# A change to a kernel

A Trainium2 kernel in raw Bass. Each change is traced through the code before it is run; then its result is given, and at the end why.

## The inputs

From the reference program:

~~~python
kernel_name = 'mk_early_fusion_embed_d1_tok_img1024_r4_794f15'
~~~

The reference program's inputs, by name, type and shape:

~~~text
x: float32 [16, 3, 96, 96]
x_txt: int32 [16, 32]
L0_tok_W: float32 [256, 768]
L0_tok_b: float32 [256]
L0_txt_weight_l: float32 [32000, 128]
L0_txt_weight_r: float32 [128, 256]
L0_attn_W_q: float32 [256, 1024]
L0_attn_W_k: float32 [256, 1024]
L0_attn_W_v: float32 [256, 1024]
L0_attn_W_gate: float32 [256, 1024]
L0_attn_b_gate: float32 [1024]
L0_attn_W_o: float32 [1024, 256]
L0_ffn_Wg: float32 [256, 8]
L0_ffn_W1: float32 [8, 256, 512]
L0_ffn_b1: float32 [8, 512]
L0_ffn_W2: float32 [8, 512, 256]
L0_ffn_b2: float32 [8, 256]
~~~

## The kernel

This version passes the check below. Parts that the changes do not touch are left out, as marked.

~~~python
from contextlib import ExitStack
import numpy as np
import concourse.bass as bass
from concourse import mybir
F32 = mybir.dt.float32
F32R = mybir.dt.float32r
I32 = mybir.dt.int32
U32 = mybir.dt.uint32
ALU = mybir.AluOpType
ACT = mybir.ActivationFunctionType
AX_X = mybir.AxisListType.X
P = 128
B, NP, NT = 16, 36, 32
T = NP + NT
TOK = B * T
D, PD = 256, 768
KE = 128
VOCAB = 32000
H, DK = 16, 64
HP = H // 2
E, FH = 8, 512
DC, PC, FC = D // P, PD // P, FH // P
HALF = TOK // 2
GB = 4
G = B // GB
GT = GB * T
HB = B // 2
U_LIMIT = 1e25
LN_EPS = 1e-5
MATS = 4
GATE, KEY, QUERY, VALUE = range(MATS)
# ... lines 32 to 37 stand in the diff
        def sem(name):
            return ctx.enter_context(nc.semaphore(name))
        cursor = [16512]
        def sb(name, shape, dt=F32, at=None):
            c = cursor if at is None else at
            t = nc.alloc_sbuf_tensor_at(name, shape, dt, offset=c[0])
            c[0] += -(-int(np.prod(shape[1:])) * 4 // 32) * 32
            assert c[0] <= nc.sbuf_usable_end
            return t
        hT = sb("hT", [P, DC, TOK])
        xnhi = sb("xnhi", [P, DC, TOK], F32R)
        xnlo = sb("xnlo", [P, DC, TOK], F32R)
        oT = sb("oT", [P, HP, TOK])
        wo = sb("wo", [P, HP, D])
        causal = sb("causal", [P, 2, GT])
        causal_bits = sb("causal_bits", [P, 2, GT], U32)
        first = sb("first", [P, HALF])
        ident = sb("ident", [P, P])
# ... lines 56 to 61 stand in the diff
        ok_sum = sb("ok_sum", [1, 1], I32)
        wg = sb("wg", [P, DC, E])
# ... lines 64 to 69 stand in the diff
        topi = sb("topi", [P, RT, 8], U32)
        topf = sb("topf", [P, RT, 8])
        pick = sb("pick", [P, 2, RT, E])
        rs = sb("rs", [P, 4, RT])
# ... lines 74 to 78 left out
        idx_u = sb("idx_u", [P, G], U32)
        start = cursor[0]
        pt = sb("pt", [P, 2, PC, HB * NP])
        wtok = sb("wtok", [P, PC, D])
        gath = sb("gath", [P, G, KE])
        gT = sb("gT", [P, B * NT])
        wr = sb("wr", [P, D])
        over = [start]
# ... lines 87 to 89 left out
        e_g = sb("e_g", [P, TOK])
        u_g = sb("u_g", [P, TOK])
        U = sb("U", [P, TOK])
        A = sb("A", [P, TOK])
        qraw = sb("qraw", [P, TOK])
        kU = [sb(f"kU{i}", [P, TOK]) for i in range(2)]
# ... lines 96 to 100 left out
        wraw = [sb(f"wraw{i}", [P, WA + 1]) for i in range(2)]
        bneg = [sb(f"bneg{i}", [P, 1]) for i in range(2)]
        whi = [sb(f"whi{i}", [P, MATS, DC, P], F32R) for i in range(2)]
# ... lines 104 to 114 stand in the diff
        f1lo = [sb(f"f1lo{i}", [P, DC, FH], F32R, at=over) for i in range(2)]
        f2hi = [sb(f"f2hi{i}", [P, FC, D], F32R, at=over) for i in range(2)]
        f2lo = [sb(f"f2lo{i}", [P, FC, D], F32R, at=over) for i in range(2)]
        fbias = [sb(f"fbias{i}", [P, FC + DC], at=over) for i in range(2)]
        hf = [sb(f"hf{i}", [P, HALF], at=over) for i in range(2)]
# ... lines 120 to 125 stand in the diff
        gk = [sb(f"gk{i}", [P, TOK], at=over) for i in range(2)]
        gv = [sb(f"gv{i}", [P, TOK], at=over) for i in range(2)]
        head_sum = sb("head_sum", [P, P], at=over)
        assert over[0] <= pb_end
        assert cursor[0] <= nc.sbuf_usable_end, cursor[0]
        ps = ctx.enter_context(nc.psum_tensor("ps", [P, 8, 512], F32))
        def slot(k, n=GT):
            return ps[:, 2 * k:2 * k + 2, 0:n]
        def half(t, c, lead=()):
            return t[(slice(None),) + lead + (slice(c * HALF, (c + 1) * HALF),)].rearrange(
# ... lines 136 to 147 stand in the diff
        s_whi, s_wlo = sem("s_whi"), sem("s_wlo")
        s_proj, s_exp, s_u, s_scan, s_ku = sem("s_proj"), sem("s_exp"), sem("s_u"), sem("s_scan"), sem("s_ku")
        s_uok, s_qraw, s_a, s_qa = sem("s_uok"), sem("s_qraw"), sem("s_a"), sem("s_qa")
# ... lines 151 to 158 stand in the diff
        s_f1hi, s_f1lo, s_f2hi, s_f2lo = sem("s_f1hi"), sem("s_f1lo"), sem("s_f2hi"), sem("s_f2lo")
        s_w1mm, s_relu, s_h1hi, s_h1lo = sem("s_w1mm"), sem("s_relu"), sem("s_h1hi"), sem("s_h1lo")
        s_w2mm, s_comb, s_acc = sem("s_w2mm"), sem("s_comb"), sem("s_acc")
        s_out = sem("s_out")
        s_gw, s_gset, s_gproj, s_gread, s_gterm, s_gbc, s_gdone = (
            sem(n) for n in ("s_gw", "s_gset", "s_gproj", "s_gread", "s_gterm", "s_gbc", "s_gdone"))
        s_link, s_link2, s_first = sem("s_link"), sem("s_link2"), sem("s_first")
        block = ctx.enter_context(nc.Block())
        def early(n, count):
            return isinstance(n, int) and n < count
# ... lines 169 to 179 stand in the diff
                sp.dma_start(wraw[hp % 2][:], w_attn[hp]).then_inc(s_wload[hp % 2], 16)
                if hp == 1:
                    sp.dma_start(wo[:], w_o).then_inc(s_wo, 16)
                    sp.dma_start(wg[:], w_gate).then_inc(s_wg, 16)
            for e in range(2):
                sp.dma_start(fraw[e][:], w_ffn[e]).then_inc(s_fload[e], 16)
            sp.wait_ge(s_ok, 1)
            in_range = sp.value_load(ok_sum[0:1, 0:1], min_val=0, max_val=P)
            with sp.If(in_range < P):
                with sp.Fori(0, HP) as hp:
                    sp.wait_ge(s_gdone, hp + 1)
# ... lines 191 to 203 left out
            for c in range(2):
                sp.wait_ge(s_acc, 4 * (E - 1) + 2 * (c + 1))
                sp.dma_start(out[:, :, c * HALF:(c + 1) * HALF],
                             hT[:, :, c * HALF:(c + 1) * HALF]).then_inc(s_out, 16)
            sp.wait_ge(s_out, 32)
        def three(pe, outs, pairs):
            for n, dst in enumerate(outs):
                for i, (shi, slo, mhi, mlo) in enumerate(pairs):
                    pe.matmul(dst, slo, mhi[n], start=(i == 0), stop=False)
                    pe.matmul(dst, shi, mlo[n], start=False, stop=False)
                    last = pe.matmul(dst, shi, mhi[n], start=False, stop=(i == len(pairs) - 1))
# ... lines 215 to 279 stand in the diff
                    pe.wait_ge(s_v, 4 * hp + g)
                for b in range(GB):
                    t = slice((GB * g + b) * T, (GB * g + b + 1) * T)
                    dst = ps[0:T, 6, b * P:(b + 1) * P]
                    for m in range(DC):
                        pe.matmul(dst, xnlo[:, m, t], whi[par][:, VALUE, m, :], start=(m == 0), stop=False)
                        pe.matmul(dst, xnhi[:, m, t], wlo[par][:, VALUE, m, :], start=False, stop=False)
                        last = pe.matmul(dst, xnhi[:, m, t], whi[par][:, VALUE, m, :],
                                         start=False, stop=(m == DC - 1))
                last.then_inc(s_vmm, 1)
            def pair_scores(a, par, g):
# ... lines 291 to 293 left out
                for h in range(2):
                    rows = slice(DK * h, DK * (h + 1))
                    for b in range(GB):
                        t = slice((GB * g + b) * T, (GB * g + b + 1) * T)
                        last = pe.matmul(ps[0:T, 4 + h, b * T:(b + 1) * T], kU[par][rows, t], qA[par][rows, t],
                                         start=True, stop=True)
                last.then_inc(s_pmm, 1)
            def mix(a, par, g):
# ... lines 302 to 305 left out
                for b in range(GB):
                    for h in range(2):
                        last = pe.matmul(ps[DK * h:DK * (h + 1), 7, b * T:(b + 1) * T],
                                         vb[par][0:T, GB * g + b, DK * h:DK * (h + 1)],
                                         pb[g % 2][0:T, h, b * T:(b + 1) * T], start=True, stop=True)
                last.then_inc(s_omm, 1)
            def pair_step(hp, par):
                projections(hp, par)
                pair_scores(hp - 1, 1 - par, 0)
                for g in range(G):
                    values(hp, par, g)
# ... lines 317 to 324 stand in the diff
            pair_step(1, 1)
            with pe.Fori(2, HP, 2) as i:
                pair_step(i, 0)
                pair_step(i + 1, 1)
            pe.wait_ge(s_okcol, 1)
            pe.matmul(ps[0:1, 0, 0:1], ok_col[:, 0:1], ones[:, 0:1], start=True, stop=True).then_inc(s_okmm, 1)
# ... lines 331 to 333 left out
            def general():
                with pe.Fori(0, HP) as hp:
                    pe.wait_ge(s_gw, 16 * hp + 16)
                    pe.wait_ge(s_gdone, hp + 1)
                    for mat in range(MATS):
                        pe.wait_ge(s_gread, 4 * hp + mat + 1)
                        for c in range(2):
                            for j in range(2):
                                for m in range(DC):
                                    w = wraw[0][:, (mat * DC + m) * P:(mat * DC + m + 1) * P]
                                    last = pe.matmul(ps[:, 2 * c + j, 0:GT], w, half(gx, c, (m,))[:, j, :],
                                                     start=(m == 0), stop=(m == DC - 1))
                        last.then_inc(s_gproj, 1)
                    with pe.Fori(0, T) as d:
                        pe.wait_ge(s_gterm, T * hp + d + 1)
                        for c in range(2):
                            for j in range(2):
                                last = pe.matmul(ps[:, 2 * c + j, 0:GT], head_sum[:], half(gprod, c)[:, j, :],
                                                 start=True, stop=True)
                        last.then_inc(s_gbc, 1)
            pe.wait_ge(s_ok, 1)
# ... lines 355 to 385 stand in the diff
                for j in range(FC):
                    n = 8 * e + 4 * c + j
                    if not (early(e, 1) and c == 0 and j < 2):
                        pe.wait_ge(s_relu, n - 1)
                    pairs = [(f1hi[par][:, m, j * P:(j + 1) * P], f1lo[par][:, m, j * P:(j + 1) * P],
                              [half(xnhi, c, (m,))[:, i, :] for i in range(2)],
                              [half(xnlo, c, (m,))[:, i, :] for i in range(2)]) for m in range(DC)]
                    three(pe, [ps[:, 2 * (j % 2) + i, 0:GT] for i in range(2)], pairs).then_inc(s_w1mm, 1)
            def down(e, par, c):
                if c == 0:
                    pe.wait_ge(s_f2lo, e + 1)
                pe.wait_ge(s_h1lo, 8 * e + 4 * c + 4)
                for m in range(DC):
                    if not (early(e, 1) and c == 0):
                        pe.wait_ge(s_comb, 4 * e + 2 * c + m - 1)
                    pairs = [(f2hi[par][:, j, m * P:(m + 1) * P], f2lo[par][:, j, m * P:(m + 1) * P],
                              [banks(h1hi[:, c, j, :])[:, i, :] for i in range(2)],
                              [banks(h1lo[:, c, j, :])[:, i, :] for i in range(2)]) for j in range(FC)]
                    three(pe, [ps[:, 4 + 2 * m + i, 0:GT] for i in range(2)], pairs).then_inc(s_w2mm, 1)
            def expert_step(e, par):
# ... lines 406 to 414 stand in the diff
            last.then_inc(s_sctmm, 1)
            pe.wait_ge(s_sct, 1)
            expert_step(0, 0)
            with pe.Fori(1, E - 1, 2) as i:
                expert_step(i, 1)
                expert_step(i + 1, 0)
            for c in range(2):
# ... lines 422 to 476 stand in the diff
                    act.wait_ge(s_omm, 4 * hp - 4)
                act.activation(vb[par][0:T, GB * g:GB * (g + 1), :].rearrange("p b n -> p (b n)"), ps[0:T, 6, :], ACT.Copy).then_inc(s_v, 1)
            def evacuate_o(a, g):
# ... lines 480 to 497 stand in the diff
            with act.Fori(2, HP - 2, 2) as i:
                pair_step(i, 0, 8 * i + 16)
# ... lines 500 to 504 left out
            def general():
                with act.Fori(0, HP) as hp:
                    act.wait_ge(s_gw, 16 * hp + 16)
                    act.wait_ge(s_gdone, hp + 1)
                    act.activation(bneg[0][:], wraw[0][:, WA:WA + 1], ACT.Copy, scale=-1.0).then_inc(s_gset, 1)
                    act.wait_ge(s_gset, hp + 1)
                    act.wait_ge(s_gproj, 4 * hp + 1)
                    for c in range(2):
                        last = act.activation(half(ga, c), slot(c), ACT.Exp, bias=bneg[0][:], scale=-1.0)
                    last.then_inc(s_gread, 1)
            act.wait_ge(s_ok, 1)
# ... lines 516 to 524 stand in the diff
                    act.wait_ge(s_comb, 4 * e - 4)
                    act.wait_ge(s_w1mm, 8 * e - 8)
                act.activation(f1hi[par][:].rearrange("p a n -> p (a n)"), fraw[par][:, 0:WF], ACT.Copy).then_inc(s_f1hi, 1)
                if not early(e, 2):
                    act.wait_ge(s_w2mm, 4 * e - 4)
                act.activation(f2hi[par][:].rearrange("p a n -> p (a n)"), fraw[par][:, WF:2 * WF], ACT.Copy)
                act.activation(fbias[par][:], fraw[par][:, 2 * WF:FPACK], ACT.Copy).then_inc(s_f2hi, 1)
            def relu(e, par, c):
                act.wait_ge(s_f2hi, e + 1)
                for j in range(FC):
                    n = 8 * e + 4 * c + j
                    act.wait_ge(s_w1mm, n + 1)
                    if not (early(e, 1) and c == 0 and j < 2):
                        act.wait_ge(s_h1lo, n - 1)
                    act.activation(banks(hf[j % 2][:]), slot(j % 2), ACT.Relu, bias=fbias[par][:, j:j + 1]
                                   ).then_inc(s_relu, 1)
            def expert_step(e, par, fload):
# ... lines 542 to 552 stand in the diff
            expert_step(0, 0, 16)
            with act.Fori(1, E - 1, 2) as i:
# ... lines 555 to 557 left out
        def _(dve):
# ... lines 559 to 565 left out
            link(dve.tensor_scalar(idx_n[:], idx_f[:], 0.0, float(VOCAB), ALU.is_lt, ALU.mult))
            link(dve.tensor_tensor(idx_f[:], idx_f[:], idx_n[:], ALU.add))
            dve.tensor_scalar(idx_u[:], idx_f[:], 0.0, float(VOCAB - 1), ALU.max, ALU.min).then_inc(s_idx, 1)
# ... lines 569 to 605 stand in the diff
                    if not early(hp, 1):
                        dve.wait_ge(s_a, 4 * hp - 2 + 2 * c)
# ... lines 608 to 617 stand in the diff
            def invert(hp, g):
                if not early(hp, 1):
                    dve.wait_ge(s_qa, 2 * hp - 1 + g // 2)
                dve.reciprocal(A[:, g * GT:(g + 1) * GT], U[:, g * GT:(g + 1) * GT]).then_inc(s_a, 1)
            def mask(a, g):
# ... lines 623 to 625 left out
                dve.tensor_tensor(pb[g % 2][0:T].bitcast(U32), ps[0:T, 4:6, 0:GT].bitcast(U32), causal_bits[0:T],
                                  ALU.bitwise_and).then_inc(s_p, 1)
            def pair_step(hp, par):
                decay(hp, par)
# ... lines 630 to 636 stand in the diff
            decay(0, 0)
            for g in range(G):
# ... lines 639 to 643 left out
            dve.wait_ge(s_uok, HP + 1)
            dve.tensor_reduce(ok_col[:], u_ok[:], AX_X, ALU.min).then_inc(s_okcol, 1)
            dve.wait_ge(s_okmm, 1)
            dve.tensor_copy(ok_sum[:], ps[0:1, 0, 0:1]).then_inc(s_ok, 1)
# ... lines 648 to 650 left out
            def general():
# ... lines 652 to 661 left out
                with dve.Fori(0, HP) as hp:
# ... lines 663 to 672 left out
                    with dve.Fori(0, T, 2) as d:
                        for i in range(2):
# ... lines 675 to 680 left out
                            dve.wait_ge(s_gbc, T * hp + d + i + 1)
# ... lines 682 to 686 left out
                    dve.tensor_copy(oT[:, bass.ds(hp, 1), :], gsum[:].unsqueeze(1))
                    dve.drain().then_inc(s_gdone, 1)
            in_range = dve.value_load(ok_sum[0:1, 0:1], min_val=0, max_val=P)
# ... lines 690 to 707 stand in the diff
            link(dve.tensor_reduce(rs[:, 1, :], pr[:], AX_X, ALU.add))
            link(dve.reciprocal(rs[:, 1, :], rs[:, 1, :]))
            link(dve.tensor_tensor(pr[:], pr[:], wide(rs[:, 1, :]), ALU.mult))
            for r in range(RT):
                last = dve.max(top[:, r, :], pr[:, r, :])
            link(last)
            for r in range(RT):
                last = dve.max_index(topi[:, r, :], top[:, r, :], pr[:, r, :])
            link(last)
            link(dve.tensor_copy(topf[:], topi[:]))
            link(dve.tensor_tensor(rs[:, 2, :], top[:, :, 0], top[:, :, 1], ALU.add))
            link(dve.reciprocal(rs[:, 2, :], rs[:, 2, :]))
            for i in range(2):
# ... lines 721 to 736 stand in the diff
                    if not (early(e, 1) and c == 0):
                        dve.wait_ge(s_acc, 4 * e + 2 * c + m - 1)
                    dve.scalar_tensor_tensor(banks(ytmp[m][:]), slot(2 + m), fbias[par][:, FC + m:FC + m + 1],
                                             half(scb[par], c), ALU.add, ALU.mult).then_inc(s_comb, 1)
            def expert_step(e, par, scb_count):
                dve.wait_ge(s_scb[par], scb_count)
# ... lines 743 to 751 stand in the diff
                expert_step(i + 1, 0, 8 * i + 24)
            dve.wait_ge(s_scb[1], 16 * (E // 2))
            for c in range(2):
# ... lines 755 to 767 stand in the diff
            pool.memset(ones[:], 1.0).then_inc(s_const, 1)
# ... lines 769 to 774 stand in the diff
            pool.memset(causal[:], 1.0).then_inc(s_link2, 1)
            pool.wait_ge(s_link2, 1)
            pool.memset(first[:].rearrange("p (b t) -> p b t", t=T)[:, :, 0:1], 1.0)
            keep = causal[:].rearrange("p h (b t) -> p (h b) t", t=T)
            pool.affine_select(out=keep, in_=keep, compare_op=ALU.is_ge, fill=0.0, base=0,
                               pattern=[[0, 2 * GB], [1, T]], channel_multiplier=-1).then_inc(s_const, 1)
# ... lines 781 to 785 left out
            def scale_q(hp, par):
                for c in range(2):
# ... lines 788 to 791 left out
                    tok = slice(c * HALF, (c + 1) * HALF)
# ... lines 793 to 872 left out
~~~

## The check

Each version is built for the chip and then run in the instruction-level simulator with its race detector on. The run must end, and the outputs must be finite and agree with the reference within bounds. A version can fail by a data race, a semaphore race, a deadlock, NaN or inf, wrong values, a read of memory that it has not written, or a refusal by the build. The simulator fills memory that was never written with NaN and refuses most reads of bytes that still belong to an earlier tile. The race detector takes semaphore waits and drains, with what follows from them, as order. Queue order serves between TensorE's matmuls and transposes, except in the row-tile case below; on another engine it does not order a compute instruction's write after an earlier compute instruction's read, whatever the distance. It also counts as data races, when nothing orders them, two engines on one PSUM bank and 32-partition quadrant, reads included; two matmuls from different row tiles of one tiling mode into one bank and quadrant; and two Pool instructions in which different Q7 cores both read or both write the same 16 partitions, the cores being counted from each operand's start partition. A wait on an engine's compute instruction covers its earlier compute instructions. Most reads of SBUF or PSUM bytes last written under another tensor's name are refused, padding included.

## Change 1, to the kernel above

~~~diff
--- before.py
+++ after.py
@@ -32,6 +32,7 @@
 WA = MATS * DC * P
 WF = DC * FH
 FPACK = 2 * WF + FC + DC
+EP = 3
 RT = -(-TOK // P)
 def build(nc, x_idx, patches, w_tok, b_tok, w_l, w_r, w_attn, w_o, w_gate, w_ffn, out, scores_dram):
     with ExitStack() as ctx:
@@ -56,6 +57,7 @@
         mean_w = sb("mean_w", [P, P])
         ones = sb("ones", [P, 1])
         eps = sb("eps", [P, 1])
+        warm = sb("warm", [P, 1])
         btok = sb("btok", [P, DC])
         u_ok = sb("u_ok", [P, B])
         ok_col = sb("ok_col", [P, 1])
@@ -64,6 +66,7 @@
         wghi = sb("wghi", [P, DC, E], F32R)
         wglo = sb("wglo", [P, DC, E], F32R)
         iota_e = sb("iota_e", [P, RT, E])
+        lgT = sb("lgT", [E, TOK])
         lg = sb("lg", [P, RT, E])
         pr = sb("pr", [P, RT, E])
         top = sb("top", [P, RT, 8])
@@ -104,11 +107,6 @@
         wlo = [sb(f"wlo{i}", [P, MATS, DC, P], F32R) for i in range(2)]
         attn_end = cursor[0]
         over = [start]
-        xc = sb("xc", [P, 2, DC, HALF], at=over)
-        sq = sb("sq", [P, 2, DC, HALF], at=over)
-        std = sb("std", [P, 2, HALF], at=over)
-        rstd = sb("rstd", [P, 2, HALF], at=over)
-        over = [start]
         h1hi = sb("h1hi", [P, 2, FC, HALF], F32R, at=over)
         h1lo = sb("h1lo", [P, 2, FC, HALF], F32R, at=over)
         f1hi = [sb(f"f1hi{i}", [P, DC, FH], F32R, at=over) for i in range(2)]
@@ -120,6 +118,8 @@
         ytmp = [sb(f"ytmp{i}", [P, HALF], at=over) for i in range(2)]
         scb = [sb(f"scb{i}", [P, TOK], at=over) for i in range(2)]
         cursor[0] = max(cursor[0], over[0])
+        xc = sb("xc", [P, 2, DC, HALF])
+        std = sb("std", [P, 2, HALF])
         over = [start]
         gx = sb("gx", [P, DC, TOK], at=over)
         gq, ga, gsum, gprod = (sb(n, [P, TOK], at=over) for n in ("gq", "ga", "gsum", "gprod"))
@@ -136,12 +136,16 @@
                 "p (j n) -> p j n", j=2)
         def banks(t):
             return t.rearrange("p (j n) -> p j n", j=2)
+        def squares(c):
+            return oT[:, DC * c:DC * (c + 1), 0:HALF]
+        def rstd(c):
+            return oT[:, 2 * DC + c, 0:HALF]
         s_idx_in, s_idx, s_gath = sem("s_idx_in"), sem("s_idx"), sem("s_gath")
-        s_pt = [sem("s_pt0"), sem("s_pt1")]
-        s_wtok, s_wr, s_wo, s_wg = sem("s_wtok"), sem("s_wr"), sem("s_wo"), sem("s_wg")
+        s_emb_in = [sem(f"s_emb_in{i}") for i in range(EP + 1)]
+        s_wr, s_wo, s_wg = sem("s_wr"), sem("s_wo"), sem("s_wg")
         s_const = sem("s_const")
-        s_gt_mm, s_gt, s_emb_mm, s_emb = sem("s_gt_mm"), sem("s_gt"), sem("s_emb_mm"), sem("s_emb")
-        s_txt = sem("s_txt")
+        s_gt_mm, s_gt = sem("s_gt_mm"), sem("s_gt")
+        s_patch_mm, s_text_mm, s_emb, s_txt = sem("s_patch_mm"), sem("s_text_mm"), sem("s_emb"), sem("s_txt")
         s_mean, s_xc, s_sq, s_var, s_std = sem("s_mean"), sem("s_xc"), sem("s_sq"), sem("s_var"), sem("s_std")
         s_rstd, s_xn, s_xnhi, s_xnlo = sem("s_rstd"), sem("s_xn"), sem("s_xnhi"), sem("s_xnlo")
         s_wload = [sem("s_wload0"), sem("s_wload1")]
@@ -151,8 +155,8 @@
         s_vmm, s_v, s_pmm, s_p, s_omm, s_o = (sem(n) for n in ("s_vmm", "s_v", "s_pmm", "s_p", "s_omm", "s_o"))
         s_okcol, s_okmm, s_ok, s_way = sem("s_okcol"), sem("s_okmm"), sem("s_ok"), sem("s_way")
         s_womm, s_h2 = sem("s_womm"), sem("s_h2")
-        s_wgs, s_lgmm, s_prob, s_exps, s_sc, s_sctmm, s_sct = (
-            sem(n) for n in ("s_wgs", "s_lgmm", "s_prob", "s_exps", "s_sc", "s_sctmm", "s_sct"))
+        s_wgs, s_lgmm, s_lgt, s_lgtok, s_prob, s_exps, s_sc, s_sctmm, s_sct = (
+            sem(n) for n in ("s_wgs", "s_lgmm", "s_lgt", "s_lgtok", "s_prob", "s_exps", "s_sc", "s_sctmm", "s_sct"))
         s_scd = sem("s_scd")
         s_scb = [sem("s_scb0"), sem("s_scb1")]
         s_fload = [sem("s_fload0"), sem("s_fload1")]
@@ -169,11 +173,14 @@
         @block.sync
         def _(sp):
             sp.dma_start(idx_i[:], x_idx).then_inc(s_idx_in, 16)
-            sp.dma_start(wtok[:], w_tok).then_inc(s_wtok, 16)
-            for c in range(2):
-                sp.dma_start(pt[:, c], patches[c]).then_inc(s_pt[c], 16)
-            sp.dma_start(wr[:], w_r).then_inc(s_wr, 16)
-            sp.dma_start(btok[:], b_tok).then_inc(s_wr, 16)
+            for i in range(EP):
+                k = slice(i * PC // EP, (i + 1) * PC // EP)
+                sp.dma_start(wtok[:, k], w_tok[:, k]).then_inc(s_emb_in[i], 16)
+                sp.dma_start(pt[:, 0, k], patches[0, :, k]).then_inc(s_emb_in[i], 16)
+                if i == 0:
+                    sp.dma_start(wr[:], w_r).then_inc(s_wr, 16)
+                    sp.dma_start(btok[:], b_tok).then_inc(s_wr, 16)
+            sp.dma_start(pt[:, 1], patches[1]).then_inc(s_emb_in[EP], 16)
             for hp in range(HP):
                 if hp >= 2:
                     sp.wait_ge(s_wlo, hp - 1)
@@ -215,65 +222,69 @@
             return last
         @block.tensor
         def _(pe):
-            pe.wait_ge(s_wtok, 16)
-            for c in range(2):
-                pe.wait_ge(s_pt[c], 16)
-                for m in range(DC):
-                    for k in range(PC):
+            def embed_patches(c):
+                for k in range(PC):
+                    if c == 0 and k % (PC // EP) == 0:
+                        pe.wait_ge(s_emb_in[k // (PC // EP)], 32)
+                    if c == 1 and k == 0:
+                        pe.wait_ge(s_emb_in[EP], 16)
+                    for m in range(DC):
                         last = pe.matmul(ps[:, 4 * c + m, 0:HB * NP], wtok[:, k, m * P:(m + 1) * P],
                                          pt[:, c, k, :], start=(k == 0), stop=(k == PC - 1))
-                    last.then_inc(s_emb_mm, 1)
-            pe.wait_ge(s_const, 5)
-            for g in range(G):
-                pe.wait_ge(s_gath, 16 * (g + 1))
-                last = pe.transpose(ps[:, 7, g * P:(g + 1) * P], gath[:, g, :], ident[:])
-            last.then_inc(s_gt_mm, 1)
-            pe.wait_ge(s_gt, 1)
-            pe.wait_ge(s_wr, 32)
-            for c in range(2):
+                last.then_inc(s_patch_mm, 1)
+            def embed_text(c):
+                if c == 0:
+                    pe.wait_ge(s_const, 5)
+                    pe.wait_ge(s_gath, 16 * G)
+                    for g in range(G):
+                        last = pe.transpose(ps[:, 7, g * P:(g + 1) * P], gath[:, g, :], ident[:])
+                    last.then_inc(s_gt_mm, 1)
+                    pe.wait_ge(s_gt, 1)
+                    pe.wait_ge(s_wr, 32)
                 for m in range(DC):
-                    pe.matmul(ps[:, 4 * c + 2 + m, 0:HB * NT], wr[:, m * P:(m + 1) * P],
-                              gT[:, c * HB * NT:(c + 1) * HB * NT], start=True, stop=True
-                              ).then_inc(s_emb_mm, 1)
-            def stats(k):
-                for c in range(2):
-                    n = 2 * k + c
-                    if k == 0:
-                        pe.wait_ge(s_emb, 2 * (c + 1))
-                        pe.wait_ge(s_txt, 2 * (c + 1))
-                    else:
-                        pe.wait_ge(s_h2, 2 * (c + 1))
-                    for j in range(2):
-                        for m in range(DC):
-                            last = pe.matmul(ps[:, 4 * c + j, 0:GT], mean_w[:], half(hT, c, (m,))[:, j, :],
-                                             start=(m == 0), stop=(m == DC - 1))
-                    last.then_inc(s_mean, 1)
-                    if c == 1:
-                        variance(k, 0)
-                variance(k, 1)
+                    last = pe.matmul(ps[:, 4 * c + 2 + m, 0:HB * NT], wr[:, m * P:(m + 1) * P],
+                                     gT[:, c * HB * NT:(c + 1) * HB * NT], start=True, stop=True)
+                last.then_inc(s_text_mm, 1)
+            def mean(k, c):
+                if k == 0:
+                    pe.wait_ge(s_emb, c + 1)
+                    pe.wait_ge(s_txt, c + 1)
+                else:
+                    pe.wait_ge(s_h2, 2 * (c + 1))
+                for j in range(2):
+                    for m in range(DC):
+                        last = pe.matmul(ps[:, 4 * c + j, 0:GT], mean_w[:], half(hT, c, (m,))[:, j, :],
+                                         start=(m == 0), stop=(m == DC - 1))
+                last.then_inc(s_mean, 1)
             def variance(k, c):
                 pe.wait_ge(s_sq, 2 * k + c + 1)
                 for j in range(2):
                     for m in range(DC):
-                        last = pe.matmul(ps[:, 4 * c + 2 + j, 0:GT], mean_w[:], banks(sq[:, c, m, :])[:, j, :],
+                        last = pe.matmul(ps[:, 4 * c + j, 0:GT], mean_w[:], banks(squares(c)[:, m, :])[:, j, :],
                                          start=(m == 0), stop=(m == DC - 1))
                 last.then_inc(s_var, 1)
             def project(hp, par, mat, c):
+                k = (c + (mat == KEY)) % 2
                 pairs = [(whi[par][:, mat, m, :], wlo[par][:, mat, m, :],
                           [half(xnhi, c, (m,))[:, j, :] for j in range(2)],
                           [half(xnlo, c, (m,))[:, j, :] for j in range(2)]) for m in range(DC)]
-                three(pe, [ps[:, 2 * c + j, 0:GT] for j in range(2)], pairs).then_inc(s_proj, 1)
+                three(pe, [ps[:, 2 * k + j, 0:GT] for j in range(2)], pairs).then_inc(s_proj, 1)
             def projections(hp, par):
                 pe.wait_ge(s_wlo, hp + 1)
                 for c in range(2):
-                    if not early(hp, 1):
-                        pe.wait_ge(s_qraw, 2 * hp - 1 + c)
+                    if early(hp, 1):
+                        pe.wait_ge(s_xnlo, c + 1)
+                    if c == 0 and not early(hp, 1):
+                        pe.wait_ge(s_qraw, 2 * hp - 1)
+                    if c == 1:
+                        pe.wait_ge(s_ku, 2 * hp + 1)
                     project(hp, par, GATE, c)
-                for c in range(2):
+                    if c == 0 and not early(hp, 1):
+                        pe.wait_ge(s_qraw, 2 * hp)
+                    if c == 1:
+                        pe.wait_ge(s_qraw, 2 * hp + 1)
+                    project(hp, par, KEY, c)
                     pe.wait_ge(s_exp, 2 * hp + 1 + c)
-                    project(hp, par, KEY, c)
-                for c in range(2):
-                    pe.wait_ge(s_ku, 2 * hp + 1 + c)
                     project(hp, par, QUERY, c)
             def values(hp, par, g):
                 if not (early(hp, 1) and g == 0):
@@ -317,8 +328,14 @@
                     if g + 1 < G:
                         pair_scores(hp - 1, 1 - par, g + 1)
                     mix(hp - 1, 1 - par, g)
-            stats(0)
-            pe.wait_ge(s_xnlo, 2)
+            embed_patches(0)
+            embed_text(0)
+            mean(0, 0)
+            embed_patches(1)
+            embed_text(1)
+            variance(0, 0)
+            mean(0, 1)
+            variance(0, 1)
             projections(0, 0)
             for g in range(G):
                 values(0, 0, g)
@@ -355,31 +372,44 @@
             in_range = pe.value_load(ok_sum[0:1, 0:1], min_val=0, max_val=P)
             with pe.If(in_range < P):
                 general()
+            def out_projection(c, m, js=(0, 1)):
+                for j in js:
+                    for a in range(HP):
+                        last = pe.matmul(ps[:, 4 * c + 2 * m + j, 0:GT], wo[:, a, m * P:(m + 1) * P],
+                                         half(oT, c, (a,))[:, j, :], start=(a == 0), stop=(a == HP - 1))
+                if js[-1] == 1:
+                    last.then_inc(s_womm, 1)
             pe.wait_ge(s_wo, 16)
-            for c in range(2):
-                pe.wait_ge(s_o, 4 * HP - 2 + 2 * c)
-                if c == 0:
-                    pe.wait_ge(s_way, 1)
-                for m in range(DC):
-                    if c == 1 and m == 0:
-                        pe.wait_ge(s_p, 4 * HP)
+            pe.wait_ge(s_o, 4 * HP - 2)
+            pe.wait_ge(s_way, 1)
+            out_projection(0, 0)
+            out_projection(0, 1)
+            pe.wait_ge(s_o, 4 * HP)
+            pe.wait_ge(s_p, 4 * HP)
+            out_projection(1, 0)
+            mean(1, 0)
+            out_projection(1, 1, (0,))
+            variance(1, 0)
+            out_projection(1, 1, (1,))
+            mean(1, 1)
+            variance(1, 1)
+            def logits():
+                pe.wait_ge(s_wgs, 2)
+                for c in range(2):
                     for j in range(2):
-                        for a in range(HP):
-                            last = pe.matmul(ps[:, 4 * c + 2 * m + j, 0:GT], wo[:, a, m * P:(m + 1) * P],
-                                             half(oT, c, (a,))[:, j, :], start=(a == 0), stop=(a == HP - 1))
-                    last.then_inc(s_womm, 1)
-            stats(1)
-            pe.wait_ge(s_xnlo, 4)
-            pe.wait_ge(s_wgs, 2)
-            for r in range(RT):
-                t0 = min(r * P, TOK - P)
-                t = slice(t0, t0 + P)
-                dst = ps[:, 0, r * E:(r + 1) * E]
-                for m in range(DC):
-                    pe.matmul(dst, xnlo[:, m, t], wghi[:, m, :], start=(m == 0), stop=False)
-                    pe.matmul(dst, xnhi[:, m, t], wglo[:, m, :], start=False, stop=False)
-                    last = pe.matmul(dst, xnhi[:, m, t], wghi[:, m, :], start=False, stop=(m == DC - 1))
-            last.then_inc(s_lgmm, 1)
+                        dst = ps[0:E, 6 - 2 * c + j, 0:GT]
+                        for m in range(DC):
+                            hi, lo = half(xnhi, c, (m,))[:, j, :], half(xnlo, c, (m,))[:, j, :]
+                            pe.matmul(dst, wglo[:, m, :], hi, start=(m == 0), stop=False)
+                            pe.matmul(dst, wghi[:, m, :], lo, start=False, stop=False)
+                            last = pe.matmul(dst, wghi[:, m, :], hi, start=False, stop=(m == DC - 1))
+                last.then_inc(s_lgmm, 1)
+            def turn_logits():
+                pe.wait_ge(s_lgt, 1)
+                for r in range(RT):
+                    t0 = min(r * P, TOK - P)
+                    last = pe.transpose(ps[:, 6, r * E:(r + 1) * E], lgT[:, t0:t0 + P], ident[0:E, 0:E])
+                last.then_inc(s_lgtok, 1)
             def up(e, par, c):
                 if c == 0:
                     pe.wait_ge(s_f1lo, e + 1)
@@ -406,9 +436,12 @@
                 for c in range(2):
                     down(e, par, c)
                     up(e + 1, 1 - par, c)
-            pe.wait_ge(s_prob, 1)
+            pe.wait_ge(s_xnlo, 3)
             up(0, 0, 0)
+            pe.wait_ge(s_xnlo, 4)
+            logits()
             up(0, 0, 1)
+            turn_logits()
             pe.wait_ge(s_sc, 1)
             for r in range(RT):
                 last = pe.transpose(ps[0:E, 4 + r // 4, (r % 4) * P:(r % 4 + 1) * P], sc[:, r, :], ident[:])
@@ -422,55 +455,48 @@
                 down(E - 1, 1, c)
         @block.scalar
         def _(act):
-            act.wait_ge(s_wr, 32)
-            for c in range(2):
+            def embed_patches(c):
+                act.wait_ge(s_patch_mm, c + 1)
                 for m in range(DC):
-                    act.wait_ge(s_emb_mm, 2 * c + m + 1)
-                    act.activation(
+                    last = act.activation(
                         hT[:, m, c * HALF:(c + 1) * HALF].rearrange("p (b t) -> p b t", t=T)[:, :, 0:NP],
                         ps[:, 4 * c + m, 0:HB * NP].rearrange("p (b t) -> p b t", t=NP),
-                        ACT.Identity, bias=btok[:, m:m + 1]).then_inc(s_emb, 1)
-            def stats(k):
-                for c in range(2):
-                    n = 2 * k + c
-                    act.wait_ge(s_xc, n + 1)
-                    act.activation(sq[:, c], xc[:, c], ACT.Square).then_inc(s_sq, 1)
-                for c in range(2):
-                    n = 2 * k + c
-                    act.wait_ge(s_var, n + 1)
-                    act.activation(banks(std[:, c, :]), slot(2 * c + 1), ACT.Sqrt, bias=eps[:]).then_inc(s_std, 1)
-                for c in range(2):
-                    n = 2 * k + c
-                    act.wait_ge(s_xn, n + 1)
-                    act.activation(xnhi[:, :, c * HALF:(c + 1) * HALF], xc[:, c], ACT.Copy).then_inc(s_xnhi, 1)
+                        ACT.Identity, bias=btok[:, m:m + 1])
+                last.then_inc(s_emb, 1)
+            def square(k, c):
+                act.wait_ge(s_xc, 2 * k + c + 1)
+                act.activation(squares(c), xc[:, c], ACT.Square).then_inc(s_sq, 1)
+            def deviation(k, c):
+                act.wait_ge(s_var, 2 * k + c + 1)
+                act.activation(banks(std[:, c, :]), slot(2 * c), ACT.Sqrt, bias=eps[:]).then_inc(s_std, 1)
+            def split_stream(k, c):
+                act.wait_ge(s_xn, 2 * k + c + 1)
+                act.activation(xnhi[:, :, c * HALF:(c + 1) * HALF], xc[:, c], ACT.Copy).then_inc(s_xnhi, 1)
+            def load_table(func):
+                act.activation(warm[:], eps[:], func)
             def split_pair(hp, par, wload):
                 act.wait_ge(s_wload[par], wload)
                 if not early(hp, 2):
                     act.wait_ge(s_vmm, 4 * hp - 4)
                 act.activation(whi[par][:].rearrange("p a b n -> p (a b n)"), wraw[par][:, 0:WA], ACT.Copy)
                 act.activation(bneg[par][:], wraw[par][:, WA:WA + 1], ACT.Copy, scale=-1.0).then_inc(s_whi, 1)
-            def evacuate(hp, par):
+            def evacuate(hp, par, c):
+                tok = slice(c * HALF, (c + 1) * HALF)
                 act.wait_ge(s_whi, hp + 1)
-                for c in range(2):
-                    act.wait_ge(s_proj, 6 * hp + 1 + c)
-                    if not early(hp, 1):
-                        act.wait_ge(s_u, 2 * hp - 1 + c)
-                    act.activation(half(e_g, c), slot(c), ACT.Exp, bias=bneg[par][:], scale=-1.0
-                                   ).then_inc(s_exp, 1)
-                for c in range(2):
-                    act.wait_ge(s_exp, 2 * hp + 1 + c)
-                    if not early(hp, 1):
-                        act.wait_ge(s_scan, 2 * hp - 1 + c)
-                    tok = slice(c * HALF, (c + 1) * HALF)
-                    act.activation(u_g[:, tok].rearrange("p (b t) -> p b t", t=T)[:, :, 1:T],
-                                   e_g[:, tok].rearrange("p (b t) -> p b t", t=T)[:, :, 1:T],
-                                   ACT.Copy, bias=1.0).then_inc(s_u, 1)
-            def evacuate_q(hp):
-                for c in range(2):
-                    act.wait_ge(s_proj, 6 * hp + 5 + c)
-                    if not early(hp, 1):
-                        act.wait_ge(s_qa, 2 * hp - 1 + c)
-                    act.activation(half(qraw, c), slot(c), ACT.Copy).then_inc(s_qraw, 1)
+                act.wait_ge(s_proj, 6 * hp + 3 * c + 1)
+                if not early(hp, 1):
+                    act.wait_ge(s_u, 2 * hp - 1 + c)
+                act.activation(half(e_g, c), slot(c), ACT.Exp, bias=bneg[par][:], scale=-1.0).then_inc(s_exp, 1)
+                act.wait_ge(s_exp, 2 * hp + 1 + c)
+                if not early(hp, 1):
+                    act.wait_ge(s_scan, 2 * hp - 1 + c)
+                act.activation(u_g[:, tok].rearrange("p (b t) -> p b t", t=T)[:, :, 1:T],
+                               e_g[:, tok].rearrange("p (b t) -> p b t", t=T)[:, :, 1:T],
+                               ACT.Copy, bias=1.0).then_inc(s_u, 1)
+                act.wait_ge(s_proj, 6 * hp + 3 * c + 3)
+                if not early(hp, 1):
+                    act.wait_ge(s_qa, 2 * hp - 1 + c)
+                act.activation(half(qraw, c), slot(c), ACT.Copy).then_inc(s_qraw, 1)
             def evacuate_v(hp, par, g):
                 act.wait_ge(s_vmm, 4 * hp + g + 1)
                 if not early(hp, 2) and g == 0:
@@ -480,18 +506,29 @@
                 act.wait_ge(s_omm, 4 * a + g + 1)
                 act.activation(oT[:, bass.ds(a, 1), g * GT:(g + 1) * GT], ps[:, 7:8, 0:GT], ACT.Copy).then_inc(s_o, 1)
             def pair_step(hp, par, wload, tail=False):
-                evacuate(hp, par)
+                evacuate(hp, par, 0)
                 if not tail:
                     split_pair(hp + 1, 1 - par, wload)
-                evacuate_q(hp)
+                evacuate(hp, par, 1)
                 for g in range(G):
                     evacuate_v(hp, par, g)
                     evacuate_o(hp - 1, g)
-            stats(0)
+            act.wait_ge(s_const, 4)
+            load_table(ACT.Sqrt)
+            act.wait_ge(s_wr, 32)
+            embed_patches(0)
             split_pair(0, 0, 16)
-            evacuate(0, 0)
+            square(0, 0)
+            embed_patches(1)
+            deviation(0, 0)
+            square(0, 1)
+            deviation(0, 1)
+            load_table(ACT.Exp)
+            split_stream(0, 0)
+            split_stream(0, 1)
+            evacuate(0, 0, 0)
             split_pair(1, 1, 16)
-            evacuate_q(0)
+            evacuate(0, 0, 1)
             for g in range(G):
                 evacuate_v(0, 0, g)
             pair_step(1, 1, 32)
@@ -516,9 +553,6 @@
             in_range = act.value_load(ok_sum[0:1, 0:1], min_val=0, max_val=P)
             with act.If(in_range < P):
                 general()
-            act.wait_ge(s_wg, 16)
-            act.activation(wghi[:], wg[:], ACT.Copy).then_inc(s_wgs, 1)
-            stats(1)
             def split_expert(e, par, fload):
                 act.wait_ge(s_fload[par], fload)
                 if not early(e, 2):
@@ -542,11 +576,24 @@
                 split_expert(e + 1, 1 - par, fload)
                 for c in range(2):
                     relu(e + 1, 1 - par, c)
+            load_table(ACT.Sqrt)
+            act.wait_ge(s_wg, 16)
+            act.activation(wghi[:], wg[:], ACT.Copy).then_inc(s_wgs, 1)
             split_expert(0, 0, 16)
+            square(1, 0)
+            deviation(1, 0)
+            square(1, 1)
+            deviation(1, 1)
+            load_table(ACT.Exp)
+            split_stream(1, 0)
+            split_stream(1, 1)
+            relu(0, 0, 0)
+            act.wait_ge(s_lgmm, 1)
+            act.activation(half(lgT, 0), ps[0:E, 6:8, 0:GT], ACT.Copy)
+            act.activation(half(lgT, 1), ps[0:E, 4:6, 0:GT], ACT.Copy).then_inc(s_lgt, 1)
+            relu(0, 0, 1)
             act.wait_ge(s_prob, 1)
             act.activation(pr[:], lg[:], ACT.Exp).then_inc(s_exps, 1)
-            relu(0, 0, 0)
-            relu(0, 0, 1)
             act.wait_ge(s_sctmm, 1)
             act.activation(banks(scT[:, 0:1024]), ps[0:E, 4:6, 0:512], ACT.Copy)
             act.activation(scT[:, 1024:TOK], ps[0:E, 6, P - (TOK - 1024):P], ACT.Copy).then_inc(s_sct, 1)
@@ -569,37 +616,37 @@
             dve.memset(u_ok[:], 1.0).then_inc(s_uok, 1)
             dve.wait_ge(s_gt_mm, 1)
             dve.tensor_copy(gT[:], ps[:, 7, :]).then_inc(s_gt, 1)
-            for c in range(2):
+            def embed_text(c):
+                dve.wait_ge(s_text_mm, c + 1)
                 for m in range(DC):
-                    dve.wait_ge(s_emb_mm, 4 + 2 * c + m + 1)
-                    dve.tensor_copy(
+                    last = dve.tensor_copy(
                         hT[:, m, c * HALF:(c + 1) * HALF].rearrange("p (b t) -> p b t", t=T)[:, :, NP:T],
-                        ps[:, 4 * c + 2 + m, 0:HB * NT].rearrange("p (b t) -> p b t", t=NT)).then_inc(s_txt, 1)
-            def stats(k):
-                for c in range(2):
-                    n = 2 * k + c
-                    dve.wait_ge(s_mean, n + 1)
-                    if k == 0:
-                        dve.wait_ge(s_emb, 2 * (c + 1))
-                        dve.wait_ge(s_txt, 2 * (c + 1))
-                    for m in range(DC):
-                        last = dve.tensor_tensor(banks(xc[:, c, m, :]), half(hT, c, (m,)), slot(2 * c), ALU.subtract)
-                    last.then_inc(s_xc, 1)
-                for c in range(2):
-                    n = 2 * k + c
-                    dve.wait_ge(s_std, n + 1)
-                    dve.reciprocal(rstd[:, c, :], std[:, c, :]).then_inc(s_rstd, 1)
-                    dve.wait_ge(s_rstd, n + 1)
-                    dve.wait_ge(s_sq, n + 1)
-                    for m in range(DC):
-                        last = dve.tensor_tensor(xc[:, c, m, :], xc[:, c, m, :], rstd[:, c, :], ALU.mult)
-                    last.then_inc(s_xn, 1)
-                for c in range(2):
-                    n = 2 * k + c
-                    dve.wait_ge(s_xnhi, n + 1)
-                    tok = slice(c * HALF, (c + 1) * HALF)
-                    dve.tensor_tensor(xnlo[:, :, tok], xc[:, c], xnhi[:, :, tok].bitcast(F32), ALU.subtract
-                                      ).then_inc(s_xnlo, 1)
+                        ps[:, 4 * c + 2 + m, 0:HB * NT].rearrange("p (b t) -> p b t", t=NT))
+                last.then_inc(s_txt, 1)
+            def centre(k, c):
+                dve.wait_ge(s_mean, 2 * k + c + 1)
+                if k == 0:
+                    dve.wait_ge(s_emb, c + 1)
+                    dve.wait_ge(s_txt, c + 1)
+                else:
+                    dve.wait_ge(s_h2, 2 * (c + 1))
+                for m in range(DC):
+                    last = dve.tensor_tensor(banks(xc[:, c, m, :]), half(hT, c, (m,)), slot(2 * c), ALU.subtract)
+                last.then_inc(s_xc, 1)
+            def normalise(k, c):
+                n = 2 * k + c
+                dve.wait_ge(s_std, n + 1)
+                dve.reciprocal(rstd(c), std[:, c, :]).then_inc(s_rstd, 1)
+                dve.wait_ge(s_rstd, n + 1)
+                dve.wait_ge(s_sq, n + 1)
+                for m in range(DC):
+                    last = dve.tensor_tensor(xc[:, c, m, :], xc[:, c, m, :], rstd(c), ALU.mult)
+                last.then_inc(s_xn, 1)
+            def split_stream(k, c):
+                dve.wait_ge(s_xnhi, 2 * k + c + 1)
+                tok = slice(c * HALF, (c + 1) * HALF)
+                dve.tensor_tensor(xnlo[:, :, tok], xc[:, c], xnhi[:, :, tok].bitcast(F32), ALU.subtract
+                                  ).then_inc(s_xnlo, 1)
             def decay(hp, par):
                 for c in range(2):
                     dve.wait_ge(s_u, 2 * hp + c + 1)
@@ -608,10 +655,10 @@
                     dve.tensor_tensor_scan(U[:, c * HALF:(c + 1) * HALF], u_g[:, c * HALF:(c + 1) * HALF], first[:],
                                            1.0, ALU.mult, ALU.add).then_inc(s_scan, 1)
                     dve.wait_ge(s_scan, 2 * hp + c + 1)
-                    dve.wait_ge(s_proj, 6 * hp + 3 + c)
+                    dve.wait_ge(s_proj, 6 * hp + 3 * c + 2)
                     if c == 0 and not early(hp, 2):
                         dve.wait_ge(s_pmm, 4 * hp - 4)
-                    dve.tensor_tensor(half(kU[par], c), slot(c), half(U, c), ALU.mult).then_inc(s_ku, 1)
+                    dve.tensor_tensor(half(kU[par], c), slot(1 - c), half(U, c), ALU.mult).then_inc(s_ku, 1)
                 dve.wait_ge(s_uok, hp + 1)
                 dve.scalar_tensor_tensor(u_ok[:], U[:].rearrange("p (b t) -> p b t", t=T)[:, :, T - 1], U_LIMIT,
                                          u_ok[:], ALU.is_le, ALU.mult).then_inc(s_uok, 1)
@@ -630,7 +677,14 @@
                 for g in range(G):
                     invert(hp, g)
                     mask(hp - 1, g)
-            stats(0)
+            embed_text(0)
+            centre(0, 0)
+            embed_text(1)
+            centre(0, 1)
+            normalise(0, 0)
+            split_stream(0, 0)
+            normalise(0, 1)
+            split_stream(0, 1)
             dve.wait_ge(s_const, 6)
             dve.tensor_scalar(causal_bits[:].bitcast(I32), causal[:], -1.0, None, ALU.mult)
             dve.wait_ge(s_first, 1)
@@ -690,18 +744,37 @@
             with dve.If(in_range < P):
                 general()
             dve.drain().then_inc(s_way, 1)
-            for c in range(2):
-                for m in range(DC):
-                    dve.wait_ge(s_womm, 2 * c + m + 1)
-                    dve.tensor_tensor(half(hT, c, (m,)), half(hT, c, (m,)), slot(2 * c + m), ALU.add).then_inc(s_h2, 1)
+            def residual(c, m):
+                dve.wait_ge(s_womm, 2 * c + m + 1)
+                dve.tensor_tensor(half(hT, c, (m,)), half(hT, c, (m,)), slot(2 * c + m), ALU.add).then_inc(s_h2, 1)
+            residual(0, 0)
+            residual(0, 1)
             dve.wait_ge(s_wgs, 1)
             dve.tensor_tensor(wglo[:], wg[:], wghi[:].bitcast(F32), ALU.subtract).then_inc(s_wgs, 1)
-            dve.wait_ge(s_h2, 4)
-            stats(1)
+            residual(1, 0)
+            centre(1, 0)
+            residual(1, 1)
+            centre(1, 1)
+            normalise(1, 0)
+            split_stream(1, 0)
+            normalise(1, 1)
+            split_stream(1, 1)
+            def split_hidden(e, c):
+                for j in range(FC):
+                    n = 8 * e + 4 * c + j
+                    dve.wait_ge(s_relu, n + 1)
+                    if j == 0 and not early(e, 1):
+                        dve.wait_ge(s_w2mm, 4 * e + 2 * c - 2)
+                    dve.tensor_copy(h1hi[:, c, j, :], hf[j % 2][:]).then_inc(s_h1hi, 1)
+                    dve.wait_ge(s_h1hi, n + 1)
+                    dve.tensor_tensor(h1lo[:, c, j, :], hf[j % 2][:], h1hi[:, c, j, :].bitcast(F32), ALU.subtract
+                                      ).then_inc(s_h1lo, 1)
             def wide(t):
                 return t.unsqueeze(2).to_broadcast([P, RT, E])
-            logits = ps[:, 0, 0:RT * E].rearrange("p (r e) -> p r e", e=E)
-            dve.wait_ge(s_lgmm, 1)
+            split_hidden(0, 0)
+            split_hidden(0, 1)
+            logits = ps[:, 6, 0:RT * E].rearrange("p (r e) -> p r e", e=E)
+            dve.wait_ge(s_lgtok, 1)
             link(dve.tensor_reduce(rs[:, 0, :], logits, AX_X, ALU.max))
             dve.tensor_tensor(lg[:], logits, wide(rs[:, 0, :]), ALU.subtract).then_inc(s_prob, 1)
             dve.wait_ge(s_exps, 1)
@@ -721,16 +794,6 @@
                 link(dve.tensor_tensor(rs[:, 3, :], top[:, :, i], rs[:, 2, :], ALU.mult))
                 link(dve.tensor_tensor(pick[:, i], iota_e[:], wide(topf[:, :, i]), ALU.is_equal))
                 link(dve.tensor_tensor(pick[:, i], pick[:, i], wide(rs[:, 3, :]), ALU.mult))
-            def split_hidden(e, c):
-                for j in range(FC):
-                    n = 8 * e + 4 * c + j
-                    dve.wait_ge(s_relu, n + 1)
-                    if j == 0 and not early(e, 1):
-                        dve.wait_ge(s_w2mm, 4 * e + 2 * c - 2)
-                    dve.tensor_copy(h1hi[:, c, j, :], hf[j % 2][:]).then_inc(s_h1hi, 1)
-                    dve.wait_ge(s_h1hi, n + 1)
-                    dve.tensor_tensor(h1lo[:, c, j, :], hf[j % 2][:], h1hi[:, c, j, :].bitcast(F32), ALU.subtract
-                                      ).then_inc(s_h1lo, 1)
             def combine(e, par, c):
                 for m in range(DC):
                     dve.wait_ge(s_w2mm, 4 * e + 2 * c + m + 1)
@@ -743,9 +806,7 @@
                 for c in range(2):
                     combine(e, par, c)
                     split_hidden(e + 1, c)
-            split_hidden(0, 0)
             dve.tensor_tensor(sc[:], pick[:, 0], pick[:, 1], ALU.add).then_inc(s_sc, 1)
-            split_hidden(0, 1)
             expert_step(0, 0, 16)
             with dve.Fori(1, E - 1, 2) as i:
                 expert_step(i, 1, 8 * i + 8)
@@ -755,13 +816,6 @@
                 combine(E - 1, 1, c)
         @block.gpsimd
         def _(pool):
-            pool.wait_ge(s_idx, 1)
-            for g in range(G):
-                if g:
-                    pool.wait_ge(s_gath, 16 * g)
-                pool.indirect_dma_start(out=gath[:, g, :], out_offset=None, in_=w_l,
-                                        in_offset=bass.IndirectOffsetOnAxis(ap=idx_u[:, g:g + 1], axis=0),
-                                        bounds_check=VOCAB - 1).then_inc(s_gath, 16)
             pool.memset(ident[:], 0.0).then_inc(s_const, 1)
             pool.memset(mean_w[:], 1.0 / D).then_inc(s_const, 1)
             pool.memset(eps[:], LN_EPS).then_inc(s_const, 1)
@@ -769,6 +823,11 @@
             pool.wait_ge(s_const, 4)
             pool.affine_select(out=ident[:], in_=ident[:], compare_op=ALU.not_equal, fill=1.0, base=0,
                                pattern=[[-1, P]], channel_multiplier=1).then_inc(s_const, 1)
+            pool.wait_ge(s_idx, 1)
+            for g in range(G):
+                pool.indirect_dma_start(out=gath[:, g, :], out_offset=None, in_=w_l,
+                                        in_offset=bass.IndirectOffsetOnAxis(ap=idx_u[:, g:g + 1], axis=0),
+                                        bounds_check=VOCAB - 1).then_inc(s_gath, 16)
             pool.iota(iota_e[:], pattern=[[0, RT], [1, E]], base=0, channel_multiplier=0,
                       allow_small_or_imprecise_dtypes=True)
             pool.memset(first[:], 0.0)
~~~

### Trace

**Step 1. Hunks.**
- Constants and tiles: `EP`, `warm`, `lgT` are new. `xc` and `std` leave the overlay. `sq` and `rstd` become views of `oT`. Semaphores are renamed or added.
- Sync: `wtok` and `pt` load in three pieces on `s_emb_in[0..2]`, and the second half of the patches on `s_emb_in[3]`.
- PE head: embedding and mean/variance are per half; variance moves to banks 4c, 4c+1.
- `project`/`projections`: KEY goes to the other bank pair; the order is GATE, KEY, QUERY per half, with new waits.
- PE tail: the output projection is interleaved with LayerNorm; logits are computed transposed in banks 4–7 and turned through `lgT`.
- ACT: per-half functions, table warming, `evacuate(hp, par, c)`, earlier `split_expert(0)`, `lgT` copies.
- DVE: per-half functions, `slot(1 - c)` for `kU`, earlier `split_hidden(0, ·)`.
- Pool: constants precede the gathers; the waits between gathers are gone.

**Step 2. Loads and gathers.** PC=6 and EP=3, so k=0,2,4 wait for 32 on `s_emb_in[0,1,2]`. Each semaphore has exactly two DMAs of 16, so 32 needs both. `s_emb_in[3]` has one DMA and a wait of 16. Four gathers now share `s_gath` in flight; the Trainium skill's DMA page warns that intermediate counts of a shared semaphore prove nothing about one transfer. PE waits only for `16 * G` = 64, the full total, so no partial count is used.

**Step 3. Embedding banks.** Patches use 0,1 and 4,5; text uses 2,3 and 6,7; gather transposes use 7. `pe.wait_ge(s_gt, 1)` precedes the text writes to bank 7. `mean(0,0)` overwrites 0,1 after `s_emb` 1 and `s_txt` 1. `variance(0,0)` overwrites 0,1 while `centre` has read them: `s_sq` 1 follows ACT's wait on `s_xc` 1, so those reads are over. Half 1 repeats this in 4,5. `mean_w` and `ident` are covered by `s_const` 5, and `eps` on ACT by `s_const` 4.

**Step 4. Views of `oT`.** For k=0, `squares` occupies head pairs 0–3 and `rstd` head pairs 4–5, tokens 0:544. PE's reads finish before `s_var`; DVE's before `s_xn`, on which ACT's `split_stream` waits. ACT writes attention output later. For k=1, `square(1,0)` waits on `s_xc` 3, behind `s_h2` 2, behind both `out_projection(0, ·)`. The remaining projections read tokens 544:1088, so there is no overlap.

**Step 5. Counts in `projections`.** Order per pair: GATE0=1, KEY0=2, QUERY0=3, GATE1=4, KEY1=5, QUERY1=6. ACT waits at `6*hp+3*c+1` and `+3`; DVE at `6*hp+3*c+2`. All agree. Bank pairs: GATE0 0,1; KEY0 2,3; QUERY0 0,1; GATE1 2,3; KEY1 0,1; QUERY1 2,3. DVE reads `slot(1 - c)`: KEY0 from 2,3 and KEY1 from 0,1, as written.

**Step 6. Bank reuse within pair 0.** QUERY0 over GATE0: `s_exp` 1. GATE1 over KEY0: `s_ku` 1. KEY1 over QUERY0: `s_qraw` 1. QUERY1 over GATE1: `s_exp` 2. All covered.

**Step 7. Bank reuse from pair 0 to pair 1.** Which reader must be done before GATE0 of pair 1 enters banks 0,1? The last occupant is KEY1 of pair 0, read by DVE in `dve.tensor_tensor(half(kU[par], c), slot(1 - c), half(U, c), ALU.mult)`, raising `s_ku` to 2. PE's wait there is `pe.wait_ge(s_qraw, 2 * hp - 1)`, with hp=1 a wait for 1. That is QUERY0's evacuation, already waited for before KEY1. It says nothing about `s_ku` 2.

Other paths: between them PE runs `values(0,0,g)`, waiting on `s_v` 1, 2, 3. ACT's `evacuate_v` follows `evacuate(0,0,1)`, whose waits at hp=0 are `s_whi`, `s_proj` and `s_exp`; those on `s_u`, `s_scan` and `s_qa` are skipped by `early`. None comes from DVE's second `kU`. The other wait is `s_wlo` 2. Its producer is not printed; the printed DVE functions and sequence show none, and a Pool producer subtracting `whi` from `wraw` needs only `s_whi` 2. Only a pool queue with `scale_q(0)` completed ahead of that split could supply the order, and those lines are left out.

**Step 8. Middle and last pairs.** For hp=2, PE ran `pair_step(1,1)`, whose `mix(0, ·)` consumes `pb`. The wait lines of `mix` are hidden, but `pb` comes from DVE `mask(0,g)`, issued after `decay(1)`. That order brings `s_ku` 4 before GATE0 of pair 2, and likewise up to pair 7. After pair 7 the `ok_col` matmul in bank 0 waits on `s_okcol`, behind all DVE `kU` work. The opening is therefore only at pair 0 to pair 1, where no mask stands between. KEY0 of pair 1 in banks 2,3 waits for `s_qraw` 2, which is right.

**Step 9. Nature of the gap.** PE writes banks 0,1 while DVE may read them, all four quadrants. The PSUM page states that TensorE writing and VectorE reading one bank and quadrant together is a collision, not arbitrated. DVE's `decay` for half 1 waits for a scan over 544 columns, whereas PE only needs ACT evacuations, so PE can arrive early.

**Step 10. Tail.** `mean(1,0)` takes 0,1 after `s_h2` 2; `mean(1,1)` takes 4,5 after `s_h2` 4. `up(0,0,0)` takes 0–3 after `s_xnlo` 3. Logits use 6,7 and 4,5 after `s_xnlo` 4, hence after `deviation(1,1)`. `lgT` is fully written by ACT under that name before `s_lgt`; the transposes write bank 6 after ACT's read. `sc` transposes follow DVE's logits reads through `s_sc`. Deadlock: `up(0,0,1)` first needs `s_relu` 3, supplied by `relu(0,0,0)` before the `lgT` copy; DVE's `split_hidden(0,0)` stands before the logits wait. No cycle appears.

**Step 11. Early `split_expert(0)`.** `f1hi` overlays attention buffers. ACT has passed `s_ok`, and the last `evacuate_o` presumably precedes it in hidden lines, which would cover PE's final reads. No fault is shown.

**Step 12. Forecast.** The one gap found is GATE0 of pair 1 over KEY1 of pair 0 in banks 0,1, guarded by a wait already met. Unless hidden Pool order happens to close it, the detector should report PE's write against DVE's read. The forecast is a data race.

Verdict before the run: it fails with a data race (chance of passing: 32 in 100).

### Result

The version failed with a data race.

~~~text
PsumBankConflict: PSUM bank conflict (core 0): PE WRITE(ps) and the earlier DVE READ(ps) both use PSUM bank 0, partitions 0-31, and nothing orders them: the earlier instruction is DVE instruction #27 and engine PE is only synchronized with DVE instructions through #25.
Prior Instruction I-3254 : DVE TensorTensor wait:S[s_proj]>=5 out=[dt.float32@kU0_96_set+544:[[1088, 128], [1, 544]]] in=[dt.float32@ps_set:[[4096, 128], [512, 2], [1, 272]], dt.float32@U_93_set+544:[[1088, 128], [1, 544]]] op=AluOpType.mult  update:S[s_ku]++1
Current Instruction I-480 :  PE Matmult wait:S[s_qraw]>=1 out=[dt.float32@ps_set:[[4096, 128], [1, 272]]] in=[dt.float32r@xnhi_50_set:[[2176, 128], [1, 272]], dt.float32r@wlo1_111_set:[[1024, 128], [1, 128]]] start_tensor_calc=True stop_tensor_calc=False tile_size=(128, 128) tile_position=(0, 0) 
~~~

## Trying a fix

Step 7 found it: DVE #27 (`s_proj` 5, into `kU0`) reads bank 0; PE's I-480 waits only for `s_qraw` 1. GATE0 needs `s_ku` at `2 * hp`. The same slip, an overwrite with no wait for the old user: `split_expert(0, 0, 16)` needs `s_way` after DVE's `general()`.

~~~diff
--- before.py
+++ after.py
@@ -277,4 +277,5 @@
                     if c == 0 and not early(hp, 1):
                         pe.wait_ge(s_qraw, 2 * hp - 1)
+                        pe.wait_ge(s_ku, 2 * hp)
                     if c == 1:
                         pe.wait_ge(s_ku, 2 * hp + 1)
@@ -580,4 +581,5 @@
             act.wait_ge(s_wg, 16)
             act.activation(wghi[:], wg[:], ACT.Copy).then_inc(s_wgs, 1)
+            act.wait_ge(s_way, 1)
             split_expert(0, 0, 16)
             square(1, 0)
~~~

Each pair raises `s_ku` twice, so `2 * hp` covers KEY1 of the previous pair, whose read needs only projections already issued. `gv0` and `f1hi0` both start 34816 bytes past `start`, so ACT needs `s_way`, which DVE raises without any later ACT work. Neither wait closes a cycle. The main risk is a hidden second fault, in left-out Pool lines or in the reordered tail. Chance of passing: 83 in 100.

The patched version passed the check.

The run confirms that the patched version passes the check; it was not run on a chip. `pe.wait_ge(s_ku, 2 * hp)` cures the fault. The kept `s_qraw` wait was redundant before the patch too, since PE waits for the same count before KEY1 of the previous pair. "needs only projections already issued" is false: that read also waits for `s_u` and `s_scan`. The `s_way` hunk was not tested alone, guesses at left-out uses of `gv0`, and gives up overlap of `split_expert(0, 0, 16)` with DVE's work before `s_way`.

## Why change 1 failed

The rule comes from the Trainium skill's PSUM page and the message: two engines on one bank and quadrant need order, so a write into reused banks waits for their last reader. In the kernel before the change, `pe.wait_ge(s_qraw, 2 * hp - 1 + c)` gave it: QUERY c was the last tenant of its bank pair.

On a chip, an overlap raises `PSUM_COLLISION` with bad reads, and an earlier PE write would destroy KEY1. Not run there.

The trace in hindsight. Step 7 decided it. Step 9 adds why PE can arrive first, but its "only needs ACT evacuations" is too strong, since PE also waits for `s_wlo` 2, as step 7 says.

Step 7 left open whether hidden lines behind `s_wlo` 2 supply the order; the message settles that they do not. Step 8's order for later pairs rests on hidden wait lines of `mix`. Step 11 looked at attention buffers and not at the tiles of `general()`, where `gv0` and `f1hi0` share bytes; the failing run neither showed nor excluded a fault there. In the patched version the check found no second fault.

To carry over. When a change alternates PSUM bank pairs between products, list the last reader of each bank at the end of a loop trip, and check that the next trip's first write is ordered after that reader, by its semaphore or through a chain of other waits, above all at the first pair boundary, where no later-stage wait helps.
